# A change to a kernel

A Trainium2 kernel in raw Bass. Each change is traced through the code before it is run; then its result is given, and at the end why.

## The kernel

This version passes the check below. Parts that the changes do not touch are left out, as marked.

~~~python
import concourse.bass as bass
from concourse import mybir
from contextlib import ExitStack
def xattn_program(nc: bass.Bass, D, out: bass.AP):
    fp32 = mybir.dt.float32
    f32r = mybir.dt.float32r
    ALU = mybir.AluOpType
    ACT = mybir.ActivationFunctionType
    AX = mybir.AxisListType.X
    x_dram, ctx_dram = D["x"], D["ctx_2048"]
    B, N, C = x_dram.shape
    T, E = ctx_dram.shape[1:]
    H, DH = 20, 64
    INNER = H * DH
    FF = 4 * C
    GB = 4
    GROUPS = B // GB
    NP = H // 2
    HB = GB // 2
    HT = HB * 128
    U0 = NP * 2
    M = C - 128
    NIP = 4
    TT = T - NIP
    TS = T + NIP + 1
    D1 = C // H
    GS = TT + NIP + 1
    GV = GS + 2 * D1
    W1 = 5
    RING = {"q": 3, "kc": 2, "vc": 2}
    SCALE0, SCALE1 = DH ** -0.5, D1 ** -0.5
    SEM_SCALE, EPS_LN, EPS_L2 = 0.5, 1e-5, 1e-12
    K0 = [N, T]
    NL0 = 2 * U0
    F = FF // 128
# ... lines 36 to 48 stand in the diff
    LEAD = {"q": 2, "kc": 1, "vc": 1}
# ... lines 50 to 60 stand in the diff
            return ctx.enter_context(nc.sbuf_tensor(name, shape, dt))
        def split_weights(name, n):
            return (sb(name + "_hi", [128, n], f32r), sb(name + "_lo", [128, n], f32r),
                    sb(name + "_rem", [128, n], f32r))
        q_slice = sb("q_slice", [128, RING["q"], 3, 128], f32r)
        q_split = nc.dram_tensor("q_split", [2, NP, 128, 3, 128], fp32, kind="Internal").ap()
        w_k0 = split_weights("w_k0", INNER)
        w_v0 = split_weights("w_v0", INNER)
        kc_slice = sb("kc_slice", [128, RING["kc"], 2, 2, 128], f32r)
        kc_split = nc.dram_tensor("kc_split", [NP, 128, 2, 2, 128], fp32, kind="Internal").ap()
        vc_slice = sb("vc_slice", [128, RING["vc"], 2, 2, 256], f32r)
        vc_split = nc.dram_tensor("vc_split", [NP // 2, 128, 2, 2, 256], fp32, kind="Internal").ap()
        w_o = [sb("w_o0", [128, NP, C]), sb("w_o1", [128, NP, C])]
        w_1 = split_weights("w_1", 2 * FF)
        plain = sb("plain", [128, F + 4, C])
        w_2, w_kip, w_vip = plain[:, 0:F, :], plain[:, F:F + 2, :], plain[:, F + 2:F + 4, :]
# ... lines 77 to 88 left out
        is_ip = sb("is_ip", [TS, 1])
        not_ip = sb("not_ip", [TS, 1])
        head_of_row = sb("head_of_row", [128, 4])
        own_head = small[0:H * NIP, :].rearrange("p (h d) -> p h d", d=D1)
        p_half = sb("p_half", [128, H])
        p_mhalf = sb("p_mhalf", [128, GB])
# ... lines 95 to 101 stand in the diff
        nx = sb("nx", [128, HB, 256])
        nT = sb("nT", [128, 3, 3, HT], f32r)
        st6 = sb("st6", [128, HB, 6])
        mv = sb("mv", [128, HB, 2])
        rstd = sb("rstd", [128, HB])
        vp = sb("vp", [128, HB])
        qk = sb("qk", [128, 2, 2, HT])
# ... lines 109 to 114 stand in the diff
        OTs = sb("OTs", [128, 2, HT])
        mx = sb("mx", [128, 2, 8])
        mx1 = sb("mx1", [128, 2, 4])
# ... lines 118 to 120 left out
        from_group1 = later[0:TT, 1:3, :].rearrange("p a n -> p (a n)")
        gv = from_group1[:, 0:2 * NP * GV].rearrange("p (r q d) -> p r q d", r=2, q=NP)
        PTs1 = from_group1[:, 2 * INNER - 512:2 * INNER]
        hT = later[:, 0, :].rearrange("p (t n) -> p t n", t=F)
        lt = sb("lt", [128, HB, C])
        pick = sb("pick", [GB * NIP, GB, H * NIP])
        vip_sb = sb("vip_sb", [GB * NIP, C])
        ipTs = sb("ipTs", [H * NIP, 128])
        q1_hi = sb("q1_hi", [128, 2, HT], f32r)
        q1_lo = sb("q1_lo", [128, 2, HT], f32r)
        q1st_full = sb("q1st", [128, 2 * W1 * HT], f32r)
        q1st = q1st_full[0:96, :].rearrange("p (h w n) -> p h w n", h=2, w=W1)
        k1_hi = sb("k1_hi", [128, 2, GB, T], f32r)
        k1_lo = sb("k1_lo", [128, 2, GB, T], f32r)
        k1st = sb("k1st", [96, W1, GB, T], f32r)
# ... lines 136 to 140 left out
        r20 = sb("r20", [128, 4, H])
        n20 = sb("n20", [128, 2, H])
        o1 = sb("o1", [128, 2, H, D1])
# ... lines 144 to 150 stand in the diff
        PT = ctx.enter_context(nc.psum_tensor("PT", [128, 2, 512], fp32))
        PV = ctx.enter_context(nc.psum_tensor("PV", [128, 512], fp32))
        def sem(name):
# ... lines 154 to 160 left out
        raw_in = {k: sem(f"raw_{k}") for k in ("q", "kc", "vc")}
# ... lines 162 to 207 left out
        with nc.Block() as block:
            @block.sync
            def _(sp):
                sp.dma_start(xres[:, 0, :, :], x_dram[0:HB].rearrange("b n c -> n b c")).then_inc(x_first, 16)
                for i in range(2):
                    for src, p0, p1 in SPLITS[i][0]:
                        sp.dma_start(SPLITS[i][3][p0:p1], src).then_inc(split_in[i], 16)
                w = D["L0_xattn_a1_wq"]
                sp.dma_start(q_raw[:, 0, :], w[0:128, :]).then_inc(raw_in["q"], 16)
                for src, p0, p1 in rest_of(w):
                    sp.dma_start(q_raw[p0:p1, 1, :], src).then_inc(raw_in["q"], 16)
# ... lines 219 to 258 left out
        names = ["s1_done", "mx1_done", "exp1_done", "pt1_done", "pts1_done", "pv1_done", "x_in0", "x_in1", "x_in2", "c_in", "out_done0", "out_done1", "job_full",
# ... lines 260 to 264 left out
                 "gelu_done", "h_done", "down_added",
                 "q1_hi", "q1_done", "k1_hi", "k1_done", "kbd_done", "vip_done", "gram_done", "gv_done",
                 "qq_done", "n20_done", "d_chain", "tail_part", "sip_done", "sipe_done", "mask_done",
                 "ipT_done", "o1_done", "o1T_done", "y_done", "pool_own"]
        names += [f"q1_in{h}{w}" for h in range(2) for w in range(W1)] + [f"k1_in{w}" for w in range(W1)]
# ... lines 270 to 273 left out
        S = {n: sem(n) for n in names}
        SLICED = [("q", lambda name: name[0] == "qk"),
                  ("kc", lambda name: name[0] == "kc"),
                  ("vc", lambda name: name[0] == "v" and 2 * name[2] >= U0)]
        FIRST, LAST = -STEP // 4, STEP * GROUPS + STEP + 30
        def duo_at(beat):
            return divmod(beat, DUOS) if 0 <= beat < DUOS * GROUPS else None
        def l1_at(beat):
            g, k = divmod(beat - L1_BEAT, BEATS)
            return (g, k) if 0 <= g < GROUPS else None
        def l1_beat(g, k):
            return BEATS * g + L1_BEAT + k
        def tail_slot(g, b):
            return 3 * l1_beat(g, W1 * b + W1 - 1) + 7
        def slots(at):
            table = {}
            for t, what in at:
                table.setdefault(t, []).append(what)
# ... lines 292 to 306 stand in the diff
                      for g in range(GROUPS) for h in range(2) if g + h)
        stacks_at = slots([(STEP * g + Q1_SLOT[h] + 1 + w, ("q1", g, h, w))
                           for g in range(GROUPS) for h in range(2) for w in range(W1)]
# ... lines 310 to 319 stand in the diff
            + [(STEP * g + K1_SLOT[r], ("k1", g, r)) for g in range(GROUPS) for r in range(2)]
            + [(STEP * g + VIP_SLOT, ("vip", g, 0)) for g in range(GROUPS)]
            + [(STEP * g + CTX1_SLOT[b], ("ctx1", g, b)) for g in range(GROUPS) for b in range(GB)])
        def qk_at(t):
            duo = duo_at(t // 3 + 2)
            if t % 3 == 2 or duo is None:
                return []
            g, n = duo[0], 2 * duo[1] + t % 3
            return [("qk", g, n)] + ([("kc", g, n - U0)] if U0 <= n < U0 + NP else [])
        JOBS = [j for t in range(FIRST, LAST) for j in qk_at(t) + late_at(t)]
        JOB = {name: n for n, name in enumerate(JOBS)}
        NTH, seen = {}, {}
        for name in JOBS:
            NTH[name] = seen[name[0]] = seen.get(name[0], 0) + 1
        SLICE = {}
        for name in JOBS:
            for kind, own in SLICED:
                if own(name):
                    SLICE[name] = (kind, sum(1 for x in SLICE.values() if x[0] == kind))
        NAME_OF = {x: name for name, x in SLICE.items()}
        JOB_SLOT = {name: t for t in range(FIRST, LAST) for name in qk_at(t) + late_at(t)}
        def what_of(kind, name):
            return (name[2] // U0, name[2] % NP) if kind == "q" else name[2] % (NP if kind == "kc" else NP // 2)
# ... lines 343 to 348 left out
        AFTER_SPLITS = next(name for name in JOBS if name[0] in ("ff", "q1", "k1", "ctx1"))
# ... lines 350 to 357 left out
        def slice_tile(kind, i):
# ... lines 359 to 361 left out
            return kc_slice[:, r, :, :, :] if kind == "kc" else vc_slice[:, r, :, :, :]
        def slice_dram(kind, name):
            if kind == "q":
                return q_split[name[2] // U0, name[2] % NP]
            return kc_split[name[2]] if kind == "kc" else vc_split[name[2] % (NP // 2)]
        def read_out(name):
            freed_by = {"xT": "nT_dve", "qk": "qk_done", "kc": "kc_done", "v": "v_done", "cT": "cT_dve", "ff": "h_done",
                        "down": "down_added", "q1": "q1_done", "k1": "k1_done", "vip": "vip_done",
                        "ctx1": "gv_done", "ipT": "ipT_done", "ip": "o1_done", "oT1": "o1T_done", "y": "y_done"}
            return S[freed_by[name[0]]], NTH[name]
        def bank(name):
            return PG[JOB[name] % len(PG)]
        def x_of(g, h):
            return xres[:, (2 * g + h) % 3, :, :]
        def block_of(g, n):
            return 4 * g + n // NP
        def nT_of(k, h):
            return h if k < 2 else 2
        def l1_count(g, k):
            return GB * W1 * g + k + 1
        with nc.Block() as block:
            def wait_gv_used(engine, g, b):
                g0, b0 = divmod(GB * g + b - 2, GB)
                if g0 >= 0:
                    engine.wait_ge(S["pv1_done"], l1_count(g0, W1 * b0 + W1 - 1))
# ... lines 387 to 396 stand in the diff
                def store(g, b):
                    sp.wait_ge(S["y_done"], GB * g + b + 1)
                    sp.dma_start(out[GB * g + b], x1[:, g % 2, b, :]).then_inc(S[f"out_done{b // HB}"], 16)
                def load_x(g, h):
                    g0, h0 = divmod(2 * g + h - 3, 2)
                    if g0 >= 0:
                        sp.wait_ge(S["down_added"], NTH[("down", g0, h0)])
                    sp.dma_start(x_of(g, h), x_dram[GB * g + HB * h:GB * g + HB * h + HB].rearrange("b n c -> n b c"))\
                        .then_inc(S[f"x_in{(2 * g + h) % 3}"], 16)
                def load_slice(kind, i):
                    n = RING[kind]
                    if i >= n:
                        sp.wait_ge(S["job_full"], JOB[NAME_OF[(kind, i - n)]] + 1)
                    if NAME_OF[(kind, i)] == ("qk", 0, U0):
                        sp.wait_ge(copied, 16 * 3)
                    name = NAME_OF[(kind, i)]
                    first = FIRST_USE.get((kind, what_of(kind, name)))
                    if first is not None and i < 2 * made_up_to(kind, i):
                        if made_in_slot(kind, i % n, i):
                            sp.wait_ge(S[f"{kind}_stored{i % n}"], 16 * made_in_slot(kind, i % n, i))
                        r = first[1] % n
                        sp.wait_ge(S[f"{kind}_stored{r}"], 16 * made_in_slot(kind, r, first[1]))
                    sp.dma_start(slice_tile(kind, i).bitcast(fp32), slice_dram(kind, NAME_OF[(kind, i)]))\
                        .then_inc(S[f"{kind}_in{i % n}"], 16)
                def store_slice(kind, i):
                    sp.wait_ge(S[f"{kind}_made"], made_up_to(kind, i))
                    sp.dma_start(slice_dram(kind, NAME_OF[(kind, i)]), slice_tile(kind, i).bitcast(fp32))\
                        .then_inc(S[f"{kind}_stored{i % RING[kind]}"], 16)
                def load_split(i):
                    if i >= 10:
                        sp.wait_ge(S["kc_made"], NP)
                    elif i == 5:
                        sp.wait_ge(S["q_made"], NP)
                    else:
                        sp.wait_ge(S["split_done"], 2)
                    for src, p0, p1 in SPLITS[i][0]:
                        sp.dma_start(SPLITS[i][3][p0:p1], src).then_inc(split_in[i], 16)
                def load_raw(kind):
                    sp.wait_ge(S["split_done"], 4 if kind == "kc" else 10)
                    w = D["L0_xattn_a2_wk" if kind == "kc" else "L0_xattn_a2_wv"]
                    for c, raw in enumerate(kc_raw if kind == "kc" else vc_raw):
                        sp.dma_start(raw, w[128 * c:128 * c + 128, :]).then_inc(raw_in[kind], 16)
                for i in range(2, 4):
                    for src, p0, p1 in SPLITS[i][0]:
                        sp.dma_start(SPLITS[i][3][p0:p1], src).then_inc(split_in[i], 16)
                for t in range(FIRST, LAST):
                    if t == EARLY_SLOT:
                        for dst, src in EARLY[2:]:
                            sp.dma_start(dst, src, allow_slow_non_contiguous=True).then_inc(early_in, 16)
                    for kind, i in stores_at(t):
                        store_slice(kind, i)
                    for i in splits_at(t - 1):
                        if SPLITS[i][4]:
                            sp.wait_ge(S["split_done"], i + 1)
                        for dst, src in SPLITS[i][4]:
                            sp.dma_start(dst, src.bitcast(fp32)).then_inc(copied, 16)
                    for kind, i in slices_at(t):
                        load_slice(kind, i)
                    if t in (FIRST, 24):
                        w, src = PLAIN[0 if t == FIRST else 1]
                        sp.dma_start(w, src, allow_slow_non_contiguous=True).then_inc(wo_in, 16)
                    for i in split_loads_at(t):
                        load_split(i)
                    for kind, slot in RAW_LOAD.items():
                        if t == slot:
                            load_raw(kind)
                    if t == PLAIN_SLOT:
                        sp.wait_ge(S["vc_made"], NP // 2)
                        for dst, src in PLAIN[2:]:
                            sp.dma_start(dst, src, allow_slow_non_contiguous=True).then_inc(plain_in, 16)
                    for kind, g, h, w in stacks_at(t):
                        r, row = (0, 32 * w) if w < 4 else (1, 96)
                        if kind == "q1":
                            sp.wait_ge(S["q1_done"], 2 * g + h + 1)
                            if g > 0:
                                sp.wait_ge(S["s1_done"], l1_count(g - 1, W1 * (HB * h + HB) - 1))
                            for k, src in enumerate((q1_hi, q1_lo, q1_hi)):
                                sp.dma_start(q1st[32 * k:32 * k + 32, h, w, :].bitcast(fp32), src[row:row + 32, r, :].bitcast(fp32))\
                                    .then_inc(S[f"q1_in{h}{w}"], 16)
                        else:
                            sp.wait_ge(S["k1_done"], 2 * g + 2)
                            if g > 0:
                                sp.wait_ge(S["kbd_done"], l1_count(g - 1, W1 * (GB - 1) + w))
                            for k, src in enumerate((k1_hi, k1_hi, k1_lo)):
# ... lines 481 to 487 stand in the diff
                    for g, h in xs_at(t):
                        load_x(g, h)
                for h in range(2):
                    sp.wait_ge(S[f"out_done{h}"], 16 * HB * GROUPS)
            @block.tensor
            def _(pe):
# ... lines 494 to 507 left out
                def ctx_cols(ps, g, w, c0, t0, n):
                    for c in range(2):
                        for i, (hw, hc) in enumerate(SPLIT3):
                            last = mm(ps, w[:, c, hw, c0:c0 + 128], cT[:, g % 2, c, hc, t0:t0 + n],
                                      start=(c == 0 and i == 0), stop=(c == 1 and i == 2))
                    return last
                def ctx_rows(ps, g, w, c0, n, b, rows):
                    for c in range(2):
                        for i, (hw, hc) in enumerate(SPLIT3):
                            last = mm(ps, cT[:, g % 2, c, hc, TS * b:TS * b + rows], w[:, c, hw, c0:c0 + n],
# ... lines 518 to 530 left out
                def job(name):
                    kind, g, i = name[0], name[1], name[-1]
                    if JOB[name] >= len(PG):
                        pe.wait_ge(*read_out(JOBS[JOB[name] - len(PG)]))
# ... lines 535 to 584 left out
                    elif kind == "down":
                        pe.wait_ge(S["h_done"], NTH[("ff", g, F * i + F - 1)])
# ... lines 587 to 628 left out
                    last.then_inc(S["job_full"], 1)
# ... lines 630 to 642 left out
                def scores(g, d):
# ... lines 644 to 647 left out
                    for n in (2 * d, 2 * d + 1):
# ... lines 649 to 651 left out
                        if n >= U0:
                            pe.wait_ge(S["kc_done"], NP * g + p + 1)
# ... lines 654 to 692 left out
                def scores1(g, k, turned):
                    b, w, j = k // W1, k % W1, l1_count(g, k)
                    h = b // HB
                    if turned:
                        pe.wait_ge(S["pts_done"], turned)
                    if j > 1:
                        pe.wait_ge(S["exp1_done"], j - 1)
                    if b % HB == 0:
                        pe.wait_ge(S[f"q1_in{h}{w}"], 16 * 3 * (g + 1))
                    pe.wait_ge(S["kbd_done"], j)
                    mm(PT[:, 1, 0:4 * T], q1st[:, h, w, 128 * (b % HB):128 * (b % HB) + 128],
                       kbd[:, j % 3, :, :].rearrange("p h t -> p (h t)"), start=True, stop=True)\
                        .then_inc(S["s1_done"], 1)
                    scored1[0] = j
                def probs_transposed1(g, k, turned):
                    j = l1_count(g, k)
                    pe.wait_ge(S["exp1_done"], j)
                    if turned:
                        pe.wait_ge(S["pts_done"], turned)
                    if j > 1:
                        pe.wait_ge(S["pts1_done"], j - 1)
                    for i in range(4):
                        last = tr(PT[0:TT, 0, 128 * i:128 * i + 128], SE1[:, j % 2, TT * i:TT * i + TT], ident[:, :])
                    last.then_inc(S["pt1_done"], 1)
                    turned1[0] = j
                def probs_v1(g, k, multiplied):
                    b, w, j = k // W1, k % W1, l1_count(g, k)
                    pe.wait_ge(S["pts1_done"], j)
                    if multiplied:
                        pe.wait_ge(S["ots_done"], multiplied)
                    if j > 1:
                        pe.wait_ge(S["on_done"], j - 1)
                    if w == 0:
                        pe.wait_ge(S["gv_done"], NTH[("ctx1", g, b)])
                        pe.wait_ge(S["gram_done"], NTH[("ctx1", g, b)])
                    for i in range(4):
                        off = D1 * (i % 2)
                        last = mm(PV[:, GV * i + off:GV * i + off + GS + D1], PTs1[0:TT, 128 * i:128 * i + 128],
                                  gv[:, b % 2, 2 * w + i // 2, off:off + GS + D1], start=True, stop=True)
                    last.then_inc(S["pv1_done"], 1)
                    product1[0] = j
                for t in range(FIRST, LAST):
                    beat, part = divmod(t, 3)
                    turned, multiplied = min(max(beat + 1, 0), DUOS * GROUPS), min(max(beat, 0), DUOS * GROUPS)
                    if part == 0:
                        if duo_at(beat + 1):
                            scores(*duo_at(beat + 1))
                        if duo_at(beat):
# ... lines 741 to 764 stand in the diff
                def take(name):
                    act.wait_ge(S["job_full"], JOB[name] + 1)
                    return bank(name)
                def job(name):
                    kind, g, i = name[0], name[1], name[-1]
                    if kind == "cT":
                        w = HB * TS
                        a_(cT[:, g % 2, :, 0, w * i:w * i + w], take(name)[:, 0:2 * w].rearrange("p (c n) -> p c n", c=2),
                           ACT.Copy).then_inc(S["cT_act"], 1)
                    elif kind == "xT":
                        a_(nT[:, nT_of(name[2], i), 0:2, :].rearrange("p r n -> p (r n)"), take(name)[:, :], ACT.Copy)\
                            .then_inc(S["nT_act"], 1)
                    elif kind == "qk":
                        ps = take(name)
                        w = 2 if i < U0 else 1
                        a_(qk[:, i % 2, 0:w, :].rearrange("p a n -> p (a n)"), ps[:, 0:w * HT], ACT.Copy)\
                            .then_inc(S["qk_done"], 1)
                    elif kind == "ff":
                        h, t = i // F, i % F
# ... lines 784 to 786 left out
                        if NTH[name] > 2:
                            act.wait_ge(S["h_done"], NTH[name] - 2)
                        a_(gl[:, NTH[name] % 2, :], ps[:, 0:HT], ACT.Gelu, bias=b_1[:, F + t:F + t + 1])\
                            .then_inc(S["gelu_done"], 1)
                    elif kind == "q1":
                        ps, m = take(name), 2 * g + i
                        if m > 0:
                            for w in range(W1):
# ... lines 795 to 797 left out
                    elif kind == "k1":
                        ps, r = take(name), i
                        if g > 0:
                            for w in range(W1):
                                act.wait_ge(S[f"k1_in{w}"], 16 * 3 * g)
                        a_(k1_hi[:, r, :, 0:TT], ps[:, 0:GB * TS].rearrange("p (b t) -> p b t", t=TS)[:, :, 0:TT], ACT.Copy)
                        a_(k1_hi[:, r, :, TT:T], ps[:, GB * TS:GB * TS + GB * NIP].rearrange("p (b t) -> p b t", t=NIP),
                           ACT.Copy).then_inc(S["k1_hi"], 1)
# ... lines 806 to 843 left out
                def pt1_out(g, k):
                    j = l1_count(g, k)
                    act.wait_ge(S["pt1_done"], j)
                    if j > 1:
                        act.wait_ge(S["pv1_done"], j - 1)
                    a_(PTs1[0:TT, :], PT[0:TT, 0, :], ACT.Copy).then_inc(S["pts1_done"], 1)
                def exp1(g, k):
                    j = l1_count(g, k)
                    act.wait_ge(S["mx1_done"], j)
                    act.wait_ge(S["sip_in"], j)
                    if j > 2:
                        act.wait_ge(S["qq_done"], j - 2)
                    for i in range(4):
                        last = a_(SE1[:, j % 2, TT * i:TT * i + TT], PT[:, 1, T * i:T * i + TT], ACT.Exp,
                                  bias=mx1[:, j % 2, i:i + 1])
                    last.then_inc(S["exp1_done"], 1)
                def context_squares(g, h):
# ... lines 861 to 869 stand in the diff
                        a_(csq, cin[:, b, :], ACT.Square, accum_out=cst[:, 0, b:b + 1]).then_inc(S["c_sq"], 1)
                def split_high(i):
                    parts, hi, lo, raw, _ = SPLITS[i]
                    act.wait_ge(split_in[i], 16 * len(parts))
                    a_(hi, raw, ACT.Copy, scale=SPLIT_SCALE.get(i, 1.0)).then_inc(S["split_high"], 1)
                def slice_high(kind, i):
# ... lines 876 to 879 left out
                    if i >= n:
                        act.wait_ge(S["job_full"], JOB[NAME_OF[(kind, i - n)]] + 1)
                        if made_in_slot(kind, i % n, i - 1):
                            act.wait_ge(S[f"{kind}_stored{i % n}"], 16 * made_in_slot(kind, i % n, i - 1))
                    if kind == "q":
                        p = name[2] % NP
                        a_(tile[:, 0:3:2, :], q_raw[:, :, 128 * p:128 * p + 128], ACT.Copy, scale=SCALE0)\
                            .then_inc(S["q_high"], 1)
                    else:
                        c0, w = (128 * name[2], 128) if kind == "kc" else (256 * (name[2] % (NP // 2)), 256)
                        for c, whole in enumerate(kc_raw if kind == "kc" else vc_raw):
                            last = a_(tile[:, c, 0, :], whole[:, c0:c0 + w], ACT.Copy)
# ... lines 892 to 901 stand in the diff
                    for name in qk_at(t):
# ... lines 903 to 910 stand in the diff
                            e = sip[:, b % 2, :, :]
                            a_(e, e, ACT.Exp).then_inc(S["sipe_done"], 1)
                    for g, h in preps_at(t):
                        context_squares(g, h)
                    for name in late_at(t):
                        job(name)
# ... lines 917 to 921 left out
            def _(dve):
# ... lines 923 to 928 left out
                def take(name):
                    dve.wait_ge(S["job_full"], JOB[name] + 1)
# ... lines 931 to 967 left out
                def l1_input(g, h):
                    dve.wait_ge(S["down_added"], NTH[("down", g, h)])
# ... lines 970 to 983 left out
                def job(name):
# ... lines 985 to 1002 left out
                    elif kind == "kc":
# ... lines 1004 to 1006 left out
                        v.tensor_copy(kx[:, i, :].rearrange("p (b t) -> p b t", t=T),
                                      ps[:, 0:GB * TS].rearrange("p (b t) -> p b t", t=TS)[:, :, 0:T]).then_inc(S["kc_done"], 1)
# ... lines 1009 to 1012 left out
                    elif kind == "ff":
                        h, t = i // F, i % F
                        ps = take(name)
                        dve.wait_ge(S["gelu_done"], NTH[name])
                        v.scalar_tensor_tensor(hT[:, t, :], ps[:, HT:2 * HT], b_1[:, t:t + 1],
                                               gl[:, NTH[name] % 2, :], ALU.add, ALU.mult).then_inc(S["h_done"], 1)
# ... lines 1019 to 1025 left out
                    elif kind == "k1":
                        ps, r = take(name), i
                        dve.wait_ge(S["k1_hi"], 2 * g + r + 1)
                        v.tensor_tensor(k1_lo[:, r, :, 0:TT], ps[:, 0:GB * TS].rearrange("p (b t) -> p b t", t=TS)[:, :, 0:TT],
                                        k1_hi[:, r, :, 0:TT].bitcast(fp32), ALU.subtract)
                        v.tensor_tensor(k1_lo[:, r, :, TT:T],
                                        ps[:, GB * TS:GB * TS + GB * NIP].rearrange("p (b t) -> p b t", t=NIP),
                                        k1_hi[:, r, :, TT:T].bitcast(fp32), ALU.subtract).then_inc(S["k1_done"], 1)
# ... lines 1034 to 1040 left out
                        v.tensor_copy(vip_sb[:, :], take(name)[0:GB * NIP, 0:C]).then_inc(S["vip_done"], 1)
                    elif kind == "ctx1":
                        ps = take(name)
                        dve.wait_ge(S["gram_done"], NTH[name])
# ... lines 1045 to 1058 left out
                def block_out(g, n):
                    dve.wait_ge(S["wo_done"], NL0 * g + n + 1)
                    dve.wait_ge(S["bias_added"], NORM[(g, n // U0, n // NP % 2)] + 1)
                    x = x_of(g, n // NP % 2)
                    v.tensor_tensor(x, PW[:, 0:HB * C].rearrange("p (b c) -> p b c", c=C), x, ALU.add)\
                        .then_inc(S["x_done"], 1)
# ... lines 1065 to 1070 left out
                def softmax1_in(g, k):
                    b, w, j = k // W1, k % W1, l1_count(g, k)
                    dve.wait_ge(S["s1_done"], j)
                    sc = PT[:, 1, 0:4 * T].rearrange("p (i j) -> p i j", j=T)
                    v.tensor_reduce(mx1[:, j % 2, :], sc[:, :, 0:TT], AX, ALU.max, negate=True).then_inc(S["mx1_done"], 1)
                    if w == 0 and GB * g + b >= 2:
                        dve.wait_ge(S["job_full"], JOB[("ipT",) + divmod(GB * g + b - 2, GB)] + 1)
                    v.tensor_copy(sip[:, b % 2, 4 * w:4 * w + 4, :], sc[:, :, TT:T]).then_inc(S["sip_in"], 1)
                def prob_sums(g, n):
                    m, J = NL0 * g + n, K0[n // U0]
                    dve.wait_ge(S["exp_done"], m + 1)
                    v.tensor_reduce(sums[:, n % 2, :], SE[:, n % 4, 0:4 * J].rearrange("p (i j) -> p i j", j=J), AX, ALU.add)\
                        .then_inc(S["sum_done"], 1)
                    dve.wait_ge(S["sum_done"], m + 1)
                    if m >= 2:
                        dve.wait_ge(S["p_done"], m - 1)
                    v.reciprocal(rs[:, n % 2, :], sums[:, n % 2, :]).then_inc(S["rs_done"], 1)
                def unit_out(g, n):
                    j = l1_count(g, n)
                    dve.wait_ge(S["pv1_done"], j)
                    b, w = n // W1, n % W1
                    o = PV[:, 0:4 * GV].rearrange("p (i d) -> p i d", d=GV)
                    r = rr[:, b % 2, 4 * w:4 * w + 4]
                    v.reciprocal(r.unsqueeze(2), o[:, :, D1 + T:D1 + T + 1]).then_inc(S["rr_done"], 1)
                    dve.wait_ge(S["rr_done"], j)
                    for h in range(2):
                        pv = PV[:, 0:4 * GV].rearrange("p (q d) -> p q d", d=2 * GV)\
                            [:, :, (2 * GV - D1) * h:(2 * GV - D1) * h + D1]
                        v.tensor_tensor(o1[:, b % 2, 4 * w + h:4 * w + 3 + h:2, :], pv,
                                        r[:, h:3 + h:2].unsqueeze(2).to_broadcast([128, 2, D1]), ALU.mult)
                    v.tensor_tensor(sem4[:, b % 2, 4 * w:4 * w + 4, :], o[:, :, D1 + TT:D1 + T],
# ... lines 1102 to 1107 stand in the diff
                    k, e, j = b % 2, sip[:, b % 2, :, :], GB * g + b
                    if part == 0:
                        dve.wait_ge(S["n20_done"], W1 * (j + 1))
                        then(v.tensor_tensor(r20[:, 1, :], n20[:, k, :], rr[:, k, :], ALU.mult))
                        then(v.tensor_scalar(r20[:, 2, :], r20[:, 1, :], EPS_L2, None, ALU.max))
                        v.reciprocal(r20[:, 3, :], r20[:, 2, :]).then_inc(S["tail_part"], 1)
                    elif part == 1:
# ... lines 1115 to 1125 left out
                def split_low(i):
                    parts, hi, lo, raw, _ = SPLITS[i]
                    dve.wait_ge(S["split_high"], i + 1)
                    scale = SPLIT_SCALE.get(i, 1.0)
# ... lines 1130 to 1138 left out
                def slice_low(kind, i):
                    name, tile = NAME_OF[(kind, i)], slice_tile(kind, i)
                    dve.wait_ge(S[f"{kind}_high"], made_up_to(kind, i))
                    if kind == "q":
                        p = name[2] % NP
# ... lines 1144 to 1150 left out
                    else:
                        c0, w = (128 * name[2], 128) if kind == "kc" else (256 * (name[2] % (NP // 2)), 256)
                        for c, whole in enumerate(kc_raw if kind == "kc" else vc_raw):
# ... lines 1154 to 1156 left out
                def image_probs(g, b, part):
                    e, j = sip[:, b % 2, :, :], GB * g + b
                    if part == 3:
# ... lines 1160 to 1165 left out
                        v.tensor_tensor(e, e, r20[:, 2, :].unsqueeze(2).to_broadcast([128, H, NIP]), ALU.mult)\
                            .then_inc(S["mask_done"], 1)
                for t in range(FIRST, LAST):
# ... lines 1169 to 1208 stand in the diff
                        elif 3 <= part < 5:
                            image_probs(g, b, part)
                    for kind, i in makes_at(t):
# ... lines 1212 to 1215 left out
            def _(pool):
                gp = nc.gpsimd
                own = [0]
                def then(ins):
                    own[0] += 1
                    ins.then_inc(S["pool_own"], 1)
                    pool.wait_ge(S["pool_own"], own[0])
                def rstd_of(g, k, h):
                    pool.wait_ge(S["ln_stats"], REAL_NORM[(g, k, h)] + 1)
                    then(gp.tensor_scalar(vp[:, :].unsqueeze(2), mv[:, :, 1:2], EPS_LN, None, ALU.add))
                    gp.tensor_tensor(rstd[:, :], vp[:, :], p_mhalf[:, 0:HB], ALU.pow).then_inc(S["rstd_done"], 1)
                def add_bias(g, k, h):
# ... lines 1228 to 1235 left out
                    gp.tensor_tensor(x, x, bias[:, k, :].unsqueeze(1).to_broadcast([128, HB, C]), ALU.add)\
                        .then_inc(S["bias_added"], 1)
                def norms_of(g, k):
                    b, w = k // W1, k % W1
                    pool.wait_ge(S["qq_done"], l1_count(g, k))
                    if w == 0 and GB * g + b >= 2:
                        pool.wait_ge(S["tail_part"], 4 * (GB * g + b - 2) + 1)
                    gp.tensor_tensor(n20[:, b % 2, 4 * w:4 * w + 4], qq[:, b % 2, 4 * w:4 * w + 4], p_half[:, 0:4], ALU.pow)\
                        .then_inc(S["n20_done"], 1)
                def normalise(g, n):
# ... lines 1246 to 1248 left out
                    gp.tensor_tensor(e, e, rs[:, n % 2, :].unsqueeze(2).to_broadcast([128, 4, J]), ALU.mult)\
                        .then_inc(S["p_done"], 1)
                def own_keys(g, k):
                    b, w, j = k // W1, k % W1, l1_count(g, k)
                    if b == 0:
                        pool.wait_ge(S[f"k1_in{w}"], 16 * 3 * (g + 1))
                    if j > 3:
                        pool.wait_ge(S["s1_done"], j - 3)
                    gp.tensor_tensor(kbd[:, j % 3, :, :], k1st[:, w, b, :].unsqueeze(1).to_broadcast([96, 4, T]),
                                     head_of_row[0:96, :].unsqueeze(2).to_broadcast([96, 4, T]), ALU.mult)\
                        .then_inc(S["kbd_done"], 1)
                for t in range(FIRST, LAST):
                    beat, sub = divmod(t, 3)
                    if t == GV_ONES:
                        pool.wait_ge(S["split_done"], len(SPLITS))
                        pool.wait_ge(S["vc_made"], NP // 2)
                        gp.memset(gv[:, :, :, :], 1.0).then_inc(gv_ones, 1)
                    if sub == 2 and l1_at(beat + 1):
                        own_keys(*l1_at(beat + 1))
                    if sub == 1 and duo_at(beat + 1):
# ... lines 1269 to 1275 stand in the diff
                    for g, k, h in norms_at(t):
                        if k == 3:
                            add_bias(g, k, h)
# ... lines 1279 to 1286 stand in the diff
        'L0_xattn_ff_w1', 'L0_xattn_ff_b1', 'L0_xattn_ff_w2', 'L0_xattn_ff_b2',
        'L0_xattn_ln1_g', 'L0_xattn_ln1_b', 'L0_xattn_ln2_g', 'L0_xattn_ln2_b', 'L0_xattn_ln3_g', 'L0_xattn_ln3_b',
        'L1_xattn_W_q', 'L1_xattn_W_k', 'L1_xattn_W_v', 'L1_xattn_W_k_ip', 'L1_xattn_W_v_ip', 'L1_xattn_W_out',
# ... lines 1290 to 1305 left out
~~~

## The check

Each version is built for the chip and then run in the instruction-level simulator with its race detector on. The run must end, and the outputs must be finite and agree with the reference within bounds. A version can fail by a data race, a semaphore race, a deadlock, NaN or inf, wrong values, a read of memory that it has not written, or a refusal by the build. The simulator fills memory that was never written with NaN and refuses most reads of bytes that still belong to an earlier tile.

## Change 1, to the kernel above

~~~diff
--- before.py
+++ after.py
@@ -36,13 +36,16 @@
     BEATS = 20
     STEP = 3 * BEATS
     DUOS = NL0 // 2
-    NORM_SLOT = {(0, 0): -16, (0, 1): -1, (1, 0): 17, (1, 1): 32, (2, 0): 47, (2, 1): 62, (3, 0): 56, (3, 1): 71}
-    FF_SLOT = [51, 52, 53, 53, 54, 66, 67, 68, 68, 69]
-    DOWN_SLOT = [55, 70]
-    Q1_SLOT = [58, 73]
-    PREP_SLOT = [14, 20]
-    X_SLOT = [11, 57]
-    L1_BEAT = BEATS + 1
+    NORM_SLOT = {(0, 0): 42, (0, 1): 3, (1, 0): 18, (1, 1): 33, (2, 0): 48, (2, 1): 69, (3, 0): 60, (3, 1): 84}
+    NEXT_GROUP = {(0, 0)}
+    TURN_AFTER = [5, 5, 4, 1]
+    FF_SLOT = [53, 53, 53, 56, 56, 74, 74, 74, 77, 77]
+    DOWN_SLOT = [59, 80]
+    Q1_SLOT = [62, 86]
+    PREP_SLOT = [-5, 13]
+    CONTEXT_SLOT = [-12, 0]
+    X_SLOT = [24, 60]
+    L1_BEAT = BEATS + 2
     SPLIT_SLOT = [-14, -8, -5, -4, 8, 12, 13, 13, 14, 14, 42, 44]
     SPLIT_LOAD = [None, None, None, None, 0, 7, 0, 0, 0, 0, 38, 38]
     RAW_LOAD = {"kc": 8, "vc": 17}
@@ -50,11 +53,12 @@
     PLAIN_SLOT = 45
     GV_ONES = 47
     EARLY_SLOT = -11
-    FIRST_NORM_SLOT = {(0, 0): -14}
-    VIP_SLOT = 56
-    K1_SLOT = (46, 49)
-    K1_STACK = 56
-    CTX1_SLOT = {0: 59, 1: 74, 2: 89, 3: 104}
+    FIRST_NORM_SLOT = {(0, 0): 45}
+    VIP_SLOT = 50
+    K1_SLOT = (47, 50)
+    K1_STACK = 59
+    CTX1_SLOT = {0: 65, 1: 80, 2: 95, 3: 110}
+    TAIL_JOB = {"ipT": 7, "ip": 9, "oT1": 10, "y": 12}
     ctx = ExitStack()
     with ctx:
         def sb(name, shape, dt=fp32):
@@ -95,7 +99,7 @@
         xres = sb("xres", [128, 3, HB, C])
         x1 = sb("x1", [128, 2, GB, C])
         shared = sb("shared", [128, HB, E])
-        cin, gl = shared[0:TS, :, :], shared[:, :, :]
+        cin = shared[0:TS, :, :]
         cT = sb("cT", [128, 2, 2, 2, GB * TS], f32r)
         cipT = sb("cipT", [128, 2, GB * NIP])
         cst = sb("cst", [TS, 4, HB])
@@ -109,6 +113,7 @@
         v_sb = sb("v_sb", [128, 2, HB, 4, DH])
         keys_full = sb("kx", [128, NP * GB * T])
         kx = keys_full[:, :].rearrange("p (a n) -> p a n", a=NP)
+        gl = kx[:, 0:2, 0:HT]
         SE = sb("SE", [128, 4, 512])
         SE1 = sb("SE1", [128, 2, 512])
         PTs = sb("PTs", [128, 2, 2, 512])
@@ -144,7 +149,7 @@
         sem4 = sb("sem4", [128, 2, H, NIP])
         o1T = sb("o1T", [128, 256])
         own16 = r20[:, 0, 0:16]
-        csq = k1_hi[0:TS, 0, :, :].rearrange("p b t -> p (b t)")[:, 0:E].bitcast(fp32)
+        csq = kx[0:TS, NP - 1, 0:E]
         PG = [ctx.enter_context(nc.psum_tensor(f"PG{i}", [128, 512], fp32)) for i in range(2)]
         PW = ctx.enter_context(nc.psum_tensor("PW", [128, 512], fp32))
         PS = ctx.enter_context(nc.psum_tensor("PS", [128, 2, 512], fp32))
@@ -292,15 +297,14 @@
             return lambda t: table.get(t, [])
         def norm_slot(g, k, h):
             own = FIRST_NORM_SLOT if g == 0 else {}
-            return STEP * g + own.get((k, h), NORM_SLOT[(k, h)])
+            return STEP * (g - ((k, h) in NEXT_GROUP)) + own.get((k, h), NORM_SLOT[(k, h)])
         NORMS = sorted((norm_slot(g, k, h), g, k, h) for g in range(GROUPS) for k, h in NORM_SLOT)
         NORM = {x[1:]: i for i, x in enumerate(NORMS)}
         REAL_NORM = {x[1:]: i for i, x in enumerate([y for y in NORMS if y[2] < 3])}
         norms_at = slots((x[0], x[1:]) for x in NORMS)
         preps_at = slots((STEP * g + PREP_SLOT[h], (g, h)) for g in range(GROUPS) for h in range(2))
-        tails_at = slots((tail_slot(g, b) + d, (g, b, d)) for g in range(GROUPS) for b in range(GB) for d in range(-1, 9))
-        contexts_at = slots((max(FIRST, STEP * g + (PREP_SLOT[0] + 4 if h else FF_SLOT[-1] + 1 - STEP)), (g, h))
-                            for g in range(GROUPS) for h in range(2))
+        tails_at = slots((tail_slot(g, b) + d, (g, b, d)) for g in range(GROUPS) for b in range(GB) for d in range(-1, 13))
+        contexts_at = slots((max(FIRST, STEP * g + CONTEXT_SLOT[h]), (g, h)) for g in range(GROUPS) for h in range(2))
         splits_at = slots((s, i) for i, s in enumerate(SPLIT_SLOT))
         split_loads_at = slots((s, i) for i, s in enumerate(SPLIT_LOAD) if s is not None)
         xs_at = slots((max(FIRST, STEP * (g - 1) + X_SLOT[h]), (g, h))
@@ -310,10 +314,10 @@
                           + [(STEP * g + K1_STACK + w, ("k1", g, 1, w)) for g in range(GROUPS) for w in range(W1)])
         late_at = slots(
             [(STEP * g + 3 * d + 1, ("v", g, d)) for g in range(GROUPS) for d in range(DUOS)]
-            + [(t + (1 if k == 3 else 3), ("xT", g, k, h)) for t, g, k, h in NORMS]
+            + [(t + TURN_AFTER[k], ("xT", g, k, h)) for t, g, k, h in NORMS]
             + [(STEP * g + Q1_SLOT[h], ("q1", g, h)) for g in range(GROUPS) for h in range(2)]
-            + [(STEP * g + PREP_SLOT[h] + 3, ("cT", g, h)) for g in range(GROUPS) for h in range(2)]
-            + [(tail_slot(g, b) + d, (kind, g, b)) for d, kind in ((5, "ipT"), (6, "ip"), (7, "oT1"), (8, "y"))
+            + [(STEP * g + PREP_SLOT[h] + 4, ("cT", g, h)) for g in range(GROUPS) for h in range(2)]
+            + [(tail_slot(g, b) + d, (kind, g, b)) for kind, d in TAIL_JOB.items()
                for g in range(GROUPS) for b in range(GB)]
             + [(STEP * g + DOWN_SLOT[h], ("down", g, h)) for g in range(GROUPS) for h in range(2)]
             + [(STEP * g + s, ("ff", g, i)) for g in range(GROUPS) for i, s in enumerate(FF_SLOT)]
@@ -387,10 +391,8 @@
             @block.sync
             def _(sp):
                 def load_context(g, h):
-                    if h == 0 and g >= 1:
-                        sp.wait_ge(S["h_done"], NTH[("ff", g - 1, 2 * F - 1)])
-                    elif h == 1:
-                        sp.wait_ge(S["job_full"], JOB[("cT", g, 0)] + 1)
+                    if g + h:
+                        sp.wait_ge(S["job_full"], JOB[("cT", g if h else g - 1, 1 - h)] + 1)
                     for rows, t0, t1 in ((slice(0, T), 0, T), (slice(T, T + NIP), TT, T)):
                         sp.dma_start(cin[rows, :, :], ctx_dram[GB * g + HB * h:GB * g + HB * h + HB, t0:t1, :]
                                      .rearrange("b t e -> t b e")).then_inc(S["c_in"], 16)
@@ -481,7 +483,7 @@
                                 sp.dma_start(k1st[32 * k:32 * k + 32, w, :, :].bitcast(fp32), src[row:row + 32, r, :, :].bitcast(fp32))\
                                     .then_inc(S[f"k1_in{w}"], 16)
                     for g, b, d in tails_at(t - 1):
-                        if d == 8:
+                        if d == TAIL_JOB["y"]:
                             store(g, b)
                     for g, h in contexts_at(t):
                         load_context(g, h)
@@ -741,24 +743,24 @@
                             probs_transposed(*duo_at(beat))
                         if duo_at(beat - 1):
                             probs_v(*duo_at(beat - 1))
+                    if part == 1 and l1_at(beat - 1):
+                        probs_transposed1(*l1_at(beat - 1), turned)
+                    if part == 1 and l1_at(beat):
+                        scores1(*l1_at(beat), turned)
                     for name in qk_at(t):
                         job(name)
                     for name in late_at(t):
                         if name[0] == "v":
                             job(name)
-                    if part == 1 and l1_at(beat - 1):
-                        probs_transposed1(*l1_at(beat - 1), turned)
-                    if part == 1 and l1_at(beat):
-                        scores1(*l1_at(beat), turned)
-                    for name in late_at(t):
-                        if name[0] != "v":
-                            job(name)
+                    if part == 2 and l1_at(beat - 1):
+                        probs_v1(*l1_at(beat - 1), multiplied)
                     if part == 2 and duo_at(beat - 1):
                         g, d = duo_at(beat - 1)
                         wo(g, 2 * d)
                         wo(g, 2 * d + 1)
-                    if part == 2 and l1_at(beat - 1):
-                        probs_v1(*l1_at(beat - 1), multiplied)
+                    for name in late_at(t):
+                        if name[0] != "v":
+                            job(name)
             @block.scalar
             def _(act):
                 a_ = nc.scalar.activation
@@ -861,9 +863,6 @@
                     act.wait_ge(S["c_in"], 32 * (2 * g + h + 1))
                     if g + h:
                         act.wait_ge(S["c_dve"], HB * (2 * g + h))
-                    if g > 0:
-                        for w in range(W1):
-                            act.wait_ge(S[f"k1_in{w}"], 16 * 3 * g)
                     for b in range(HB):
                         if g + h + b:
                             act.wait_ge(S["c_sq"], HB * (2 * g + h) + b)
@@ -892,10 +891,10 @@
                         last.then_inc(S[f"{kind}_high"], 1)
                 for t in range(FIRST, LAST):
                     beat, sub = divmod(t, 3)
-                    if sub == 0 and l1_at(beat - 1):
-                        exp1(*l1_at(beat - 1))
                     if sub == 0 and duo_at(beat):
                         pt_out(*duo_at(beat))
+                    if sub == 1 and l1_at(beat - 1):
+                        pt1_out(*l1_at(beat - 1))
                     if sub < 2 and duo_at(beat + 1):
                         g, d = duo_at(beat + 1)
                         exp(g, 2 * d + sub)
@@ -903,8 +902,8 @@
                         job(name)
                     if sub == 0 and duo_at(beat - 1):
                         ot_out(*duo_at(beat - 1))
-                    if sub == 1 and l1_at(beat - 1):
-                        pt1_out(*l1_at(beat - 1))
+                    if sub == 2 and l1_at(beat):
+                        exp1(*l1_at(beat))
                     for g, b, part in tails_at(t):
                         if part == 3:
                             act.wait_ge(S["sip_done"], GB * g + b + 1)
@@ -1102,6 +1101,10 @@
                                     r.unsqueeze(2).to_broadcast([128, 4, NIP]), ALU.mult)
                     gp = SE1[:, j % 2, 0:4 * TT].rearrange("p (i j) -> p i j", j=TT)
                     v.tensor_tensor(gp, o[:, :, D1:D1 + TT], gp, ALU.mult).then_inc(S["on_done"], 1)
+                def unit_norms(g, n):
+                    j = l1_count(g, n)
+                    b, w = n // W1, n % W1
+                    gp = SE1[:, j % 2, 0:4 * TT].rearrange("p (i j) -> p i j", j=TT)
                     dve.wait_ge(S["on_done"], j)
                     v.tensor_reduce(qq[:, b % 2, 4 * w:4 * w + 4], gp, AX, ALU.add).then_inc(S["qq_done"], 1)
                 def image_scores(g, b, part):
@@ -1169,40 +1172,42 @@
                     beat, sub = divmod(t, 3)
                     if sub == 0 and duo_at(beat + 1):
                         softmax_in(*duo_at(beat + 1))
-                    if sub == 1 and duo_at(beat + 1):
-                        g, d = duo_at(beat + 1)
-                        prob_sums(g, 2 * d)
-                    for name in qk_at(t):
-                        if name[0] == "kc":
-                            job(name)
-                    for name in late_at(t):
-                        if name[0] == "v":
-                            job(name)
-                    if sub == 1 and duo_at(beat + 1):
-                        g, d = duo_at(beat + 1)
-                        prob_sums(g, 2 * d + 1)
-                    if sub == 2 and l1_at(beat):
-                        softmax1_in(*l1_at(beat))
-                    if sub == 2 and duo_at(beat - 1):
-                        g, d = duo_at(beat - 1)
-                        if (2 * d + 1) % NP == NP - 1:
-                            block_out(g, 2 * d + 1)
-                    if sub == 2 and l1_at(beat - 1):
-                        unit_out(*l1_at(beat - 1))
+                    if sub == 0 and l1_at(beat - 2):
+                        unit_norms(*l1_at(beat - 2))
                     for g, h in preps_at(t - 2):
                         context_scale(g, h)
-                    for name in late_at(t):
-                        if name[0] != "v":
-                            job(name)
                     for g, k, h in norms_at(t):
                         if k == 3:
                             l1_input(g, h)
-                    for g, k, h in norms_at(t - 2):
+                    for g, k, h in norms_at(t - 3):
                         if k < 3:
                             norm_out(g, k, h)
                     for g, k, h in norms_at(t):
                         if k < 3:
                             norm_stats(g, k, h)
+                    if sub == 1 and duo_at(beat + 1):
+                        g, d = duo_at(beat + 1)
+                        prob_sums(g, 2 * d)
+                    if sub == 1 and l1_at(beat):
+                        softmax1_in(*l1_at(beat))
+                    for name in qk_at(t):
+                        if name[0] == "kc":
+                            job(name)
+                    if sub == 1 and duo_at(beat + 1):
+                        g, d = duo_at(beat + 1)
+                        prob_sums(g, 2 * d + 1)
+                    for name in late_at(t):
+                        if name[0] == "v":
+                            job(name)
+                    if sub == 2 and l1_at(beat - 1):
+                        unit_out(*l1_at(beat - 1))
+                    if sub == 2 and duo_at(beat - 1):
+                        g, d = duo_at(beat - 1)
+                        if (2 * d + 1) % NP == NP - 1:
+                            block_out(g, 2 * d + 1)
+                    for name in late_at(t):
+                        if name[0] != "v":
+                            job(name)
                     for g, b, part in tails_at(t):
                         if 0 <= part < 3:
                             image_scores(g, b, part)
@@ -1269,7 +1274,7 @@
                         g, d = duo_at(beat + 1)
                         normalise(g, 2 * d)
                         normalise(g, 2 * d + 1)
-                    for g, k, h in norms_at(t - 1):
+                    for g, k, h in norms_at(t):
                         if k < 3:
                             rstd_of(g, k, h)
                             add_bias(g, k, h)
@@ -1279,8 +1284,8 @@
                     for g, h in preps_at(t - 1):
                         pool.wait_ge(S["c_sq"], HB * (2 * g + h + 1))
                         gp.tensor_tensor(cst[:, 1, :], cst[:, 0, :], p_half[0:TS, 0:HB], ALU.pow).then_inc(S["c_pow"], 1)
-                    if sub == 2 and l1_at(beat - 1):
-                        norms_of(*l1_at(beat - 1))
+                    if sub == 0 and l1_at(beat - 2):
+                        norms_of(*l1_at(beat - 2))
 _INS = ['x', 'ctx_2048', 'fside_S_0',
         'L0_xattn_a1_wq', 'L0_xattn_a1_wk', 'L0_xattn_a1_wv', 'L0_xattn_a1_wo', 'L0_xattn_a1_bo',
         'L0_xattn_a2_wq', 'L0_xattn_a2_wk', 'L0_xattn_a2_wv', 'L0_xattn_a2_wo', 'L0_xattn_a2_bo',
~~~

### Trace

1. Hunks in order.
 - Slot tables: norms, FF, down, q1, prep, context, x, L1_BEAT 21→22, VIP/K1/CTX1, new TAIL_JOB.
 - `cin` keeps `shared`; `gl` moves to `kx[:, 0:2, 0:HT]`; `csq` moves from `k1_hi` to `kx[0:TS, NP - 1, 0:E]`.
 - `norm_slot` uses NEXT_GROUP; tails run over d in -1..12; contexts take CONTEXT_SLOT; xT uses TURN_AFTER; cT comes at prep+4.
 - `load_context`: the `h_done` wait is replaced by `job_full` of the previous cT. The store follows TAIL_JOB["y"].
 - PE: transposed1/scores1 precede the jobs; probs_v1 precedes wo; late jobs come last.
 - ACT: the `k1_in` wait is dropped from `context_squares`; pt1_out comes earlier in sub 1; exp1 moves to sub 2.
 - DVE: `unit_norms` is split off `unit_out` and runs at sub 0 two beats later; the loop is reordered; norm_out runs at t-3 and softmax1_in at sub 1.
 - Pool: rstd_of/add_bias move from t-1 to t; norms_of moves to sub 0 of beat+2.

2. Is `gl` in live keys? kc jobs write rows p=0..9 at t=60g+24..60g+37 (qk_at, duos 10..14). Rows 0 and 1 are last read by units 30 and 31, duo 15, whose scores are issued at 60g+42. The first ff is at 60g+53. ACT's gelu waits on `job_full` of an ff job that PE issues after those scores, and the Trainium skill's tensor-engine page says matmuls start and complete in program order. The last ff is at 60g+77, and the next kc write is at 60g+84 on DVE, which reads `gl` itself after waiting on `gelu_done`; that write waits for the kc job's `job_full`, which PE gives after down's wait on `h_done`, and this covers the read. Closed for the printed users of `kx`. Any staging inside `keys_full` lies in omitted lines.

3. Is `csq` in live keys? Row 9 is last read by unit 39 of g-1, with scores at 60g-6. `context_squares(g,0)` runs on ACT at 60g-5, behind exp of unit 39 at the same slot, whose input is that score. The kc write to row 9 comes at 60g+37, and the second square at 60g+13. `c_sq` goes to Pool's pow and `c_pow`, then DVE's context_scale at 60g+15, so the DVE write comes later. Dropping the `k1_in` wait matches leaving `k1_hi`. This closes, with the exp wait itself in omitted lines.

4. Is `cin` safe? load_context(0,1) at t=0 waits for cT(0,0), issued at -1. Load (1,0) at 48 waits for cT(0,1), issued at 17. `gl` no longer shares `shared`, so the removed `h_done` wait is not needed. Closed.

5. Does PE's job order still match JOBS? `qk_at`, then v, then the rest; the late_at list puts v first, so bank rotation through `read_out` sees the same order. Layer 1: scores1 at sub 1 needs `kbd_done`, made by own_keys at sub 2 of the preceding beat. exp1 at sub 2 needs `sip_in` from DVE at sub 1. The transposes follow a beat later. probs_v1 at sub 2 feeds unit_out at sub 2. No cycle appears there.

6. Are residual reads in order? block_out for units 9, 19, 29, 39 falls at 60g+17, 32, 47, 62. The norms that follow are at 18, 33, 48, 69. Norm slots modulo 60 are 42, 3, 18, 33, 48, 9, 0, 24: all distinct, so the sorted NORM counts agree with Pool's order.

7. Does Pool now block on something DVE reaches late? Pool at slot t runs `rstd_of(g, k, h)` and `add_bias(g, k, h)`. add_bias rewrites x in place: `gp.tensor_tensor(x, x, bias...)`. Its waits stand in omitted lines. norm_out is the step that needs rstd, after `rstd_done`; if it reads x itself, add_bias must wait for norm_out or overwrite its source. DVE reaches norm_out under `norms_at(t - 3)`. If so, Pool stays at slot t until DVE reaches t+3, and DVE must need nothing later from Pool in between.

8. Attention work in that window: norm (1,0) of group 0, t=18. DVE at 19 runs prob_sums, whose `p_done` count m-1 covers units normalised at Pool slot 16. PE at 21 issues scores before probs_transposed, so softmax_in at 21 can pass, norm_out follows, and Pool, if held, resumes. This case closes.

9. The norms_of case. Pool: `if sub == 0 and l1_at(beat - 2): norms_of(...)`, placed after the norms loop. For k=19 of group g, l1_beat = 20g+22+19 = 20g+41, so norms_of runs at t = 3(20g+43) = 60g+129. Norm (2,1) of group g+1 is at 60(g+1)+69 = 60g+129: the same slot. So Pool issues rstd_of and add_bias for (g+1,2,1) first, and norms_of(g,19) only after them.

10. DVE side. tail_slot(g,3) = 3(20g+41)+7 = 60g+130. There part 0 of image_scores executes `dve.wait_ge(S["n20_done"], W1 * (j + 1))`, with j=4g+3. For g=0 that is 5·4=20, and the twentieth increment is norms_of(0,19). DVE's norm_out for (g+1,2,1) comes at 60g+132, behind this wait in its program order. For g=0, if add_bias waits for norm_out: Pool at 129 holds for DVE at 132; DVE at 130 holds for Pool's later instruction at 129. With that wait, this is a closed cycle.

11. Can anything break it? `qq_done` for unit 19 is produced by unit_norms at DVE 129, ahead of the norms in that slot, and does not help if Pool, held in add_bias, has not reached norms_of. Only norms_of increments `n20_done`. It needs GROUPS ≥ 2, which the group-to-group waits and ring buffers plainly provide for, though B is not printed.

12. Other tails: k=4, 9, 14 put norms_of at 60g+84, 99, 114. At 84 only the k=3 norm (3,1) meets it, and its l1_input is at DVE 84, before the tail at 85. 99 and 114 meet no norm. Before the change norms_of(g,19) ran at 60g+125, whereas Pool's LayerNorm work fell at residues 45, 0, 18, 33, 48, 3, so no such meeting existed.

13. Weighing: the moved buffers close on the printed lines. The slot meeting of norm (2,1) with the last norms_of of the preceding group would form a DVE–Pool wait cycle on every schedule, resting on add_bias waiting for norm_out, which its in-place write requires only if norm_out reads x. Were that wait absent and norm_out a reader of x, a race would stand in its place. A hang is forecast.

Verdict before the run: it deadlocks (chance of passing: 12 in 100).

### Result

The version failed with a data race.

~~~text
RaceCondition: Single-core race (core 0)
READ(vip_sb) without proper synchronization with prior op WRITE(vip_sb) which is DVE instruction #682, but this READ is only synchronized with DVE instructions through #681.
Prior Instruction I-55319 : DVE TensorCopy wait:S[job_full]>=182 out=[dt.float32@vip_sb_set:[[160, 16], [1, 160]]] in=[dt.float32@PG1_set:[[512, 16], [1, 160]]]  update:S[vip_done]++1
Current Instruction I-7305 :  PE Matmult out=[dt.float32@PG0_set+242:[[512, 80], [1, 160]]] in=[dt.float32@vip_sb_set:[[160, 16], [1, 160]], dt.float32@pick_set+240:[[320, 16], [1, 80]]] start_tensor_calc=True stop_tensor_calc=True tile_size=(32, 128) tile_position=(0, 0)  update:S[job_full]++1
~~~

## Trying a fix

The PE matmul reads `vip_sb` with `pick_set+240`, 80 columns per image, so likely `("ctx1", 0, 3)`. The DVE copy #682 waits for `job_full` 182. Counting `JOBS`, the 182nd is `("vip", 1, 0)` at 60+50=110, and the 183rd is ctx1(0,3), also at 110: `late_at` lists vip first. `VIP_SLOT = 50` thus lets group 1 replace the single `vip_sb` before group 0's last reader. A repair needs vip after that read, before `cT` at 59 likely refills `cipT`, and before ctx1 at 65: 51 fits. A wait alone would leave wrong values. Steps 9 and 10 also name a DVE–Pool cycle at 129 to 132, not yet reached: likely real, so `norms_of` goes before the norms loop.

~~~diff
--- before.py
+++ after.py
@@ -55,5 +55,5 @@
     EARLY_SLOT = -11
     FIRST_NORM_SLOT = {(0, 0): 45}
-    VIP_SLOT = 50
+    VIP_SLOT = 51
     K1_SLOT = (47, 50)
     K1_STACK = 59
@@ -1275,4 +1275,6 @@
                         normalise(g, 2 * d)
                         normalise(g, 2 * d + 1)
+                    if sub == 0 and l1_at(beat - 2):
+                        norms_of(*l1_at(beat - 2))
                     for g, k, h in norms_at(t):
                         if k < 3:
@@ -1285,6 +1287,4 @@
                         pool.wait_ge(S["c_sq"], HB * (2 * g + h + 1))
                         gp.tensor_tensor(cst[:, 1, :], cst[:, 0, :], p_half[0:TS, 0:HB], ALU.pow).then_inc(S["c_pow"], 1)
-                    if sub == 0 and l1_at(beat - 2):
-                        norms_of(*l1_at(beat - 2))
 _INS = ['x', 'ctx_2048', 'fside_S_0',
         'L0_xattn_a1_wq', 'L0_xattn_a1_wk', 'L0_xattn_a1_wv', 'L0_xattn_a1_wo', 'L0_xattn_a1_bo',
~~~

With vip at 111, its `job_full` count follows ctx1(0,3) in PE order, so the DVE copy cannot precede that read. `norms_of` needs only `qq_done`, which DVE gives in the same slot before `norm_stats`; Pool then reaches `n20_done` 20 before any wait in `rstd_of` and `add_bias`. The job numbers shift by rule, not by hand. The remaining risk is another clash in left-out lines at the new slots, so a pass is likelier than not. Chance of passing: 72 in 100.

The patched version passed the check.

The run confirms that the race is gone with vip at 111, one slot after ctx1(0,3); the patched version was not run on a chip. `VIP_SLOT = 51` cures it and gives up one slot of vip's lead. The `norms_of` hunk was not tested alone: "likely real" guesses at left-out waits. "needs only `qq_done`" misses `tail_part` at `w == 0`. "A wait alone" overlooks a DVE wait for ctx1's `job_full` before the copy.

## Why change 1 failed

The deciding rule comes from the code: the bank wait covers `read_out` of the job two back, here k1, not the adjacent vip. Before the change, ctx1 of batch 3 of group g-1 stood at 60(g-1)+104 = 60g+44 and vip of group g at 60g+56, so the copy's wait for vip's `job_full` covered the read. A chip could be harmed: the Trainium skill's overview calls unsynchronised concurrent access to the same memory a real hazard.

The trace in hindsight. No step traced `vip_sb`. Step 1 merely lists "VIP/K1/CTX1", and step 5 checks that "bank rotation through `read_out` sees the same order" without asking which tiles that rotation leaves unordered between adjacent jobs. The printed code leaves out the ctx1 matmul itself, but `pick` per batch over a buffer holding one group's tokens pointed to it.

Steps 7 to 11 and 13 forecast a hang from an inferred wait: "add_bias must wait for norm_out". The slot arithmetic in steps 9 and 10 recounts correctly, but the premise of step 7 was never quoted from code. The first run stopped at the race, and the patched version moves `norms_of`, so neither run shows such a cycle, and a forecast should not rest on it. Step 13's "the moved buffers close" looked only at buffers whose storage or sharing changed, not at a buffer such as `vip_sb`, where only the slots of its writer and reader moved.

To carry over. When a pipelined schedule's slots are renumbered, compare the slot of the last reader of a single-buffered tile in one group with the slot of its rewrite in the next group, group step included, and settle a tie by the order within the slot. The rewrite must come after that reader and, where reader and rewrite are on different engines as here, some wait must cover the reader; here vip's `job_full` covers it only when ctx1 comes first in PE order. A bank-reuse wait two jobs back does not order adjacent jobs.
